# A change to a kernel

A Trainium2 kernel in raw Bass. Each change is traced through the code before it is run; then its result is given, and at the end why.

## The inputs

From the reference program:

~~~python
kernel_name = 'mk_adaln_d1_jaxref_r8_71baa8'
_drawn_inputs = setup_inputs
def setup_inputs(seed: int=0):
    np.random.seed(seed)
    _w = jnp.asarray
    def _L0_attn_setup():
        import jax, jax.numpy as jnp
        import numpy as np
        HIDDEN = 256
        KEY = 256
        EPS = 1e-05
        key = jax.random.key(seed)
        k1, k2, k3 = jax.random.split(key, 3)
        B, S = (4, 256)
        x = jax.random.normal(k1, (B, S, HIDDEN), dtype=jnp.float32)
        bq = 1.0 / np.sqrt(HIDDEN)
        qkv = jax.random.uniform(k2, (HIDDEN, KEY * 3), minval=-bq, maxval=bq, dtype=jnp.float32)
        bo = 1.0 / np.sqrt(KEY)
        o_proj = jax.random.uniform(k3, (KEY, HIDDEN), minval=-bo, maxval=bo, dtype=jnp.float32)
        gamma = jnp.ones((HIDDEN,), dtype=jnp.float32)
        beta = jnp.zeros((HIDDEN,), dtype=jnp.float32)
        return {'x': x, 'qkv': qkv, 'o_proj': o_proj, 'gamma': gamma, 'beta': beta}
    _L0_attn_in = _L0_attn_setup()
    def _L0_ffn_setup():
        import jax, jax.numpy as jnp
        import numpy as np
        TOP_K = 4
        key = jax.random.key(seed)
        ks = jax.random.split(key, 8)
        B, S, D, E, H, HS = (2, 256, 256, 16, 128, 512)
        scaled = lambda k, shape, fan: jax.random.normal(k, shape, jnp.float32) * fan ** (-0.5)
        return {'x': jax.random.normal(ks[0], (B, S, D), jnp.float32), 'w_router': scaled(ks[1], (D, E), D), 'we1': scaled(ks[2], (E, D, H), D), 'we3': scaled(ks[3], (E, D, H), D), 'we2': scaled(ks[4], (E, H, D), H), 'ws1': scaled(ks[5], (D, HS), D), 'ws3': scaled(ks[6], (D, HS), D), 'ws2': scaled(ks[7], (HS, D), HS)}
    _L0_ffn_in = _L0_ffn_setup()
    _L0_c = _w((lambda *s: np.random.randn(*s).astype(np.float32) * 0.05)(2, 256))
    _L0_wmod = _w((lambda *s: np.random.randn(*s).astype(np.float32) * 0.05)(256, 6 * 256) * 256 ** (-0.5))
    _d = {'L0_attn_x': _L0_attn_in['x'], 'L0_attn_qkv': _L0_attn_in['qkv'], 'L0_attn_o_proj': _L0_attn_in['o_proj'], 'L0_attn_gamma': _L0_attn_in['gamma'], 'L0_attn_beta': _L0_attn_in['beta'], 'L0_ffn_w_router': _L0_ffn_in['w_router'], 'L0_ffn_we1': _L0_ffn_in['we1'], 'L0_ffn_we3': _L0_ffn_in['we3'], 'L0_ffn_we2': _L0_ffn_in['we2'], 'L0_ffn_ws1': _L0_ffn_in['ws1'], 'L0_ffn_ws3': _L0_ffn_in['ws3'], 'L0_ffn_ws2': _L0_ffn_in['ws2'], 'L0_c': _L0_c, 'L0_wmod': _L0_wmod}
    _x0 = _d['L0_attn_x']
    _d['L0_attn_x'] = jax.random.normal(jax.random.fold_in(jax.random.key(seed), 1), (2, 1024, 256), dtype=_x0.dtype)
    del _x0
    return _d
def setup_inputs(seed=0):
    import zlib
    import numpy as np
    out = dict(_drawn_inputs(seed))
    spreads = {'L0_attn_gamma': (1.0, 0.6), 'L0_attn_beta': (0.0, 0.8)}
    factors = {'L0_attn_qkv': 5.127,
     'L0_attn_o_proj': 5.288,
     'L0_ffn_w_router': 3.585,
     'L0_ffn_we1': 3.366,
     'L0_ffn_we3': 3.273,
     'L0_ffn_we2': 3.227,
     'L0_ffn_ws1': 7.321,
     'L0_ffn_ws3': 6.899,
     'L0_ffn_ws2': 6.845}
    for name, (base, spread) in spreads.items():
        noise = np.random.default_rng([zlib.crc32(name.encode()), seed]).standard_normal(out[name].shape)
        drawn = base * np.exp(spread * noise) if base else spread * noise
        out[name] = jnp.asarray(drawn.astype(out[name].dtype))
    for name, factor in factors.items():
        out[name] = (out[name] * factor).astype(out[name].dtype)
    return out
~~~

## The kernel

This version passes the check below. Parts that the changes do not touch are left out, as marked.

~~~python
from contextlib import ExitStack
import concourse.bass as bass
from concourse import mybir
F32 = mybir.dt.float32
F32R = mybir.dt.float32r
I32 = mybir.dt.int32
U32 = mybir.dt.uint32
ALU = mybir.AluOpType
ACT = mybir.ActivationFunctionType
AX = mybir.AxisListType
PE_ENGINE, SP_ENGINE = mybir.EngineType.PE, mybir.EngineType.SP
P = 128
D = 256
DC = D // P
B, S = 2, 1024
T = B * S
NT = S // P
# ... lines 18 to 20 left out
H = 128
HS = 512
SH = HS // H
EX = SH + E
TB = 512
NB = T // TB
# ... lines 27 to 41 left out
CAP = T
XG_ROWS = E * CAP + P
NTL = (T * TOPK - E) // P + E + 1
NPAIR = NTL // 2
UNITS_SH = NB * SH
RING = 4
Y_ROWS = T * (1 + TOPK) + 2 * RING * P
LOADS = ((0, 4), (7, 12), (4, 7), (12, 16))
LOAD_OF = {e: n for n, (first, end) in enumerate(LOADS) for e in range(first, end)}
def tiles_of(n):
    return range(1 if n == NPAIR - 1 else 2)
def loads_of(n):
    return sum(len(tiles_of(m)) for m in range(n % RING, n + 1, RING))
def products(n):
    return sum(1 + len(tiles_of(m)) for m in range(n + 1))
HALVES = 2 * NB
ADDED_BY_POOL = HALVES - 2
KEPT = 4
TAIL = 3
def slot_of(t):
    return t if t < KEY_SLOTS else t - KEY_SLOTS
def key_runs(first, end):
    runs = []
    for t in range(first, end):
        if runs and slot_of(t) == runs[-1][1] + runs[-1][2]:
            runs[-1][2] += 1
        else:
            runs.append([t - first, slot_of(t), 1])
    return runs
def units_of(t):
    row, i = divmod(t, NT)
    first = row * UNITS + (i if i < BT else BT + 2 * (i - BT))
    return [(first + n // BT, n, min(BT, i + 1 - n)) for n in range(0, i + 1, BT)]
UNITS = BT + 2 * (NT - BT)
PT_RING = 3
def tile_of_unit(u):
    row, v = divmod(u, UNITS)
    return row * NT + (v if v < BT else BT + (v - BT) // 2)
GROUPS = ((0, 3), (3, 6), (6, 9), (9, 12), (12, 16))
NG = len(GROUPS)
def group_of(t):
    return next(g for g, (first, end) in enumerate(GROUPS) if first <= t < end)
def tiles_in(g):
    return GROUPS[g][1] - GROUPS[g][0]
SENDS = {s: 4 for s in range(8, 17)}
RANKED_AT = (6, 9, 12, 15)
def norms_of(s):
    if s < 0:
        return [[(n, t)] for n, t in ((1, s + 5), (2, s + 4)) if t >= 0]
    later = ((1, s + 4), (2, s + 3)) if s > 0 else ()
    group = [(n, t) for n, t in (*later, (3, s - 2)) if 0 <= t < TILES]
    return [group] if group else []
POWERS = {}
for _group in (g for s in range(FIRST, LAST + 2) for g in norms_of(s)):
    _count = len(set(POWERS.values())) + 1
    for _norm in _group:
        POWERS[_norm] = _count
# ... lines 99 to 105 stand in the diff
    yb = nc.dram_tensor("y_rows", (Y_ROWS, D), F32, kind="Internal").ap()
    ctx = ExitStack()
    with ctx:
        def sem(name):
            return ctx.enter_context(nc.semaphore(name))
        ORIGIN = (nc.sbuf_base + 31) // 32 * 32
        A, Bq, C, X1, HR = 0, 15360, 32768, 40960, 45056
        MISC = 49664
        free = [MISC]
        def at(name, where, shape, dt=F32):
            return nc.alloc_sbuf_tensor_at(name, list(shape), dt, offset=ORIGIN + 4 * where)
        def sb(name, shape, dt=F32):
            n = 1
            for m in shape[1:]:
                n *= m
            where = free[0]
            free[0] += (n + 7) // 8 * 8
            return at(name, where, shape, dt)
        w_raw_s = at("w_raw_shared", A, [P, SH, WX])
        w_lo_s = at("w_lo_shared", A, [P, SH, WX], F32R)
        w_hi_s = at("w_hi_shared", A + 3072, [P, SH, WX], F32R)
        w_raw_r = at("w_raw_routed", A + 6144, [P, E, WX])
        w_lo_r = at("w_lo_routed", A + 6144, [P, E, WX], F32R)
        qkv_sb = at("qkv_sb", A, [P, DC, 3 * D])
        o_sb = at("o_sb", A + 1536, [P, DC, D])
        wmod_sb = at("wmod_sb", A + 2048, [P, DC, 6 * D])
        wT_sb = at("wT_sb", A + 5120, [P, 3, DC, D])
        x_in = at("x_in", A + 6656, [P, 4, D])
        h = at("h", A + 7680, [P, 2, D])
        xn = at("xn", A + 8192, [P, 2, D])
        xf = at("xf", A + 8704, [P, 2, DC, P])
        probs = at("probs", A + 9216, [P, 2, S])
        mod_a = at("mod_a", A + 11264, [P, B, 3 * D])
        SCR = A + 13824
        gate_tmp = at("gate_tmp", SCR, [P, B, D])
        silu_b = at("silu_b", SCR + 512, [P, B, DC, P])
        mask_raw = at("mask_raw", SCR + 1280, [P, P])
        rpool = at("rpool", Bq, [P, 17408], F32R)
        w_hi_r = at("w_hi_routed", Bq + 3072, [P, E, WX], F32R)
        act_g = at("act_g", Bq + 15360, [P, KEPT, TB])
        act_t = at("act_t", HR, [P, KEPT, TB])
        assert KEPT * TB <= RING * 2 * D
        def unit(n):
            first = 2 * (n % 2) if n < AHEAD else (6, 0, 2)[(n - AHEAD) % TAIL]
            return first, (act_g if n < UNITS_SH - KEPT else act_t)[:, n % KEPT, :]
        h2T_hi = at("h2T_hi", C, [P, NB, DC, TB], F32R)
        h2T_lo = at("h2T_lo", C + 4096, [P, NB, DC, TB], F32R)
        xT_hi = at("xT_hi", C, [P, 2, 2, DC, P], F32R)
        gT_hi = at("gT_hi", C + 1024, [P, 2, 2, P], F32R)
        r_silu = at("r_silu", C + 1536, [P, 2, 2, H])
        xT_lo = at("xT_lo", C + 4096, [P, 2, 2, DC, P], F32R)
        gT_lo = at("gT_lo", C + 5120, [P, 2, 2, P], F32R)
        r_g = at("r_g", C + 5632, [P, 2, 2, H])
        x1 = at("x1", X1, [P, TILES, D])
        hrow = at("hrow", HR, [P, TILES, ROW])
        hrow_i = hrow[:].bitcast(I32)
        empty = at("empty", HR + (TILES - 1) * ROW, [P, ROW])
# ... lines 163 to 171 left out
        earlier = sb("earlier", [P, P])
# ... lines 173 to 206 left out
        before = sb("before", [P, E, BT])
# ... lines 208 to 242 left out
        ps = ctx.enter_context(nc.psum_tensor("ps", [P, 8, BANK], F32))
# ... lines 244 to 292 left out
        s_ab, s_y, s_silu, s_g, s_gated, s_shared = (sem(n) for n in (
# ... lines 294 to 297 left out
        s_rxT, s_rxhi, s_rxlo, s_rgu, s_rsilu, s_rg, s_rgT, s_rghi, s_rglo, s_rdown, s_ry = (sem("r_" + n) for n in (
            "xT", "xhi", "xlo", "gate_up", "silu", "g", "gT", "ghi", "glo", "down", "y"))
# ... lines 300 to 316 left out
        def _(sp):
# ... lines 318 to 393 left out
            for j in range(HALVES):
# ... lines 395 to 404 left out
        def _(pool):
# ... lines 406 to 502 left out
            pool.wait_ge(s_shared, UNITS_FIRST // SH)
# ... lines 504 to 508 left out
        def _(act):
# ... lines 510 to 537 left out
            nc.scalar.activation(wqk_hi, ps[:, 6, :].rearrange("p (c d) -> p c d", c=DC), ACT.Copy,
                                 scale=D ** -0.5).then_inc(s_wqk_hi, 1)
# ... lines 540 to 561 left out
            def silu_step(n):
                bank, whole = unit(n)
                act.wait_ge(s_ab, n + 1)
                if n < KEPT:
                    done(act, "vq", TILES - 1)
                elif n < UNITS_SH - KEPT:
                    act.wait_ge(s_y, n - KEPT + 1)
                nc.scalar.activation(whole, ps[:, bank, :], ACT.Silu).then_inc(s_silu, 1)
# ... lines 570 to 573 left out
            def norm2(t):
# ... lines 575 to 578 left out
                nc.scalar.activation(hrow[:, t, 0:D], x1[:, t, :], ACT.Identity, scale=rstd[:, 2, j:j + 1],
                                     bias=shift[:, 2, t % 4:t % 4 + 1]).then_inc(tl["z2"], 1)
            def norm2_cols(t):
# ... lines 582 to 585 left out
                for c in range(DC):
                    last = nc.scalar.activation(h2f[:, t % 2, c, :], ps[:, Y0, c * P:(c + 1) * P], ACT.Identity,
                                                scale=mod_cols[:, t // NT, 1, c:c + 1],
# ... lines 589 to 598 left out
            for s in range(FIRST, LAST + 1):
# ... lines 600 to 618 left out
                if s == LAST:
                    router_exp(NG - 2)
                    load_table(ACT.Silu)
                    silu_step(0)
# ... lines 623 to 625 left out
                    if s - 5 >= 0 and s < LAST:
                        norm2_rows(s - 5)
                    norm2_hi(s - 4)
                t = s + 2
                if 0 <= t < TILES:
                    at = slot_of(t) * P
                    done(act, "xT", t)
                    if t == 0:
                        act.wait_ge(s_ld_cols, 32)
                    done(act, "xlo", t - 2)
                    for c in range(DC):
                        last = nc.scalar.activation(xf[:, t % 2, c, :], ps[:, Y0, c * P:(c + 1) * P], ACT.Identity,
                                                    scale=cols[:, 0, c:c + 1], bias=cols[:, 1, c:c + 1])
                    last.then_inc(tl["xf"], 1)
                    done(act, "xf", t)
                    if t >= KEY_SLOTS:
                        done(act, "scores", NT - 1)
                    nc.scalar.activation(xnT_hi[:, :, at:at + P], xf[:, t % 2, :, :], ACT.Copy
                                         ).then_inc(tl["xhi"], 1)
                t = s
                if 0 <= t < TILES:
                    done(act, "negmax", t)
                    if t >= 2:
                        done(act, "pT", units_of(t - 2)[-1][0])
                    done(act, "rinv", t - 4)
                    nc.scalar.activation(probs[:, t % 2, 0:(t % NT + 1) * P], score_banks(t), ACT.Exp,
                                         bias=negmax[:, t % 4:t % 4 + 1],
                                         accum_out=rowsum[:, t % 4:t % 4 + 1]).then_inc(tl["exp"], 1)
                t = s + 1
                if 0 <= t < TILES:
                    done(act, "vq", t)
                    done(act, "scores", t - 2)
                    if t >= KEY_SLOTS:
                        done(act, "pv", NT - 1)
                    nc.scalar.activation(vq(V_HI, Q_HI, t), ps[:, Y1, :].rearrange("p (two x) -> p two x", two=2),
                                         ACT.Copy).then_inc(tl["vqhi"], 1)
                if s == -2:
                    wvo_split(0)
                    gate_a_copy()
                    load_table(ACT.Exp)
                t = s + 3
                if 0 <= t < TILES:
                    done(act, "shift2", t)
                    done(act, "xT", t - 2)
                    nc.scalar.activation(xn[:, t % 2, :], h[:, t % 2, :], ACT.Identity,
                                         scale=rstd[:, 1, place_of(2, t):place_of(2, t) + 1], bias=shift[:, 1, t % 4:t % 4 + 1]
                                         ).then_inc(tl["xn"], 1)
                if s - 1 in RANKED_AT and s < LAST:
                    router_exp(RANKED_AT.index(s - 1))
                if 12 <= s < 12 + SH:
                    split_shared(s - 12)
            norm2(TILES - 2)
            norm2_cols(TILES - 3)
            norm2_rows(TILES - 4)
            silu_step(1)
            norm2(TILES - 1)
            norm2_cols(TILES - 2)
            norm2_rows(TILES - 3)
# ... lines 684 to 690 stand in the diff
                    norm2_rows(TILES - 2)
                    norm2_hi(TILES - 1)
                if n == 3:
                    norm2_rows(TILES - 1)
                if n == 2:
                    router_exp(NG - 1)
                    load_table(ACT.Silu)
                for e in splits.get(n, []):
                    split_routed(e)
            def x_hi(n):
                act.wait_ge(s_rxT, n + 1)
                if n >= 2:
                    act.wait_ge(s_rgu, n - 2 + 1)
                nc.scalar.activation(xT_hi[:, n % 2].rearrange("p i c t -> p (i c t)"), ps[:, 6 + n % 2, :], ACT.Copy
                                     ).then_inc(s_rxhi, 1)
            def g_rows_hi(n):
                act.wait_ge(s_rgT, n + 1)
                if n >= 2:
                    act.wait_ge(s_rdown, n - 2 + 1)
                nc.scalar.activation(gT_hi[:, n % 2].rearrange("p i t -> p (i t)"), ps[:, 2 + n % 2, 0:2 * P],
                                     ACT.Copy).then_inc(s_rghi, 1)
            def silu_rows(n):
                act.wait_ge(s_rgu, n + 1)
                if n >= 2:
                    act.wait_ge(s_rg, products(n - 2))
                nc.scalar.activation(r_silu[:, n % 2], ps[:, n % 2, :].rearrange("p (i w) -> p i w", i=2)[:, :, 0:H],
                                     ACT.Silu).then_inc(s_rsilu, 1)
            def y_rows(n):
                r = n % RING
                act.wait_ge(s_rdown, n + 1)
                if n >= RING:
                    act.wait_ge(s_back[r], 16 * loads_of(n - RING))
# ... lines 723 to 728 stand in the diff
                if n == 0:
                    x_hi(1)
                if n + 2 < NPAIR:
                    x_hi(n + 2)
                if 0 <= n - 1 < NPAIR:
                    g_rows_hi(n - 1)
                if SPLIT_FIRST + n < E:
                    split_routed(SPLIT_FIRST + n)
                if 0 <= n - 2:
                    y_rows(n - 2)
            for n in range(AHEAD, UNITS_SH):
                silu_step(n)
        @block.vector
        def _(dve):
            nc.vector.memset(silu_b[:], 1.0).then_inc(s_ones, 1)
            dve.wait_ge(s_ones, 1)
            dve.wait_ge(s_siluc, 1)
            for b in range(B):
                for c in range(DC):
                    nc.vector.tensor_scalar(silu_b[:, b, c, :], silu_b[:, b, c, :], silu_c[:, b, c:c + 1], None,
                                            ALU.mult).then_inc(s_silub, 1)
            dve.wait_ge(s_wt_mm, 2)
            nc.vector.tensor_copy(wT_sb[:, 1, :, :], ps[:, 7, :].rearrange("p (k c) -> p k c", k=DC)
                                  ).then_inc(s_wt_d, 1)
            def modulation1(b):
                dve.wait_ge(s_mod1_mm, b + 1)
                nc.vector.tensor_copy(mod_a[:, b, 0:D], ps[:, b, 0:D]).then_inc(s_mod1, 1)
                nc.vector.tensor_scalar(mod_a[:, b, D:2 * D], ps[:, b, D:2 * D], 1.0, None, ALU.add
                                        ).then_inc(s_mod1, 1)
            gates = [0]
            def gate(dst, src, tmp):
                def then(ins):
                    gates[0] += 1
                    ins.then_inc(s_gt, 1)
                then(nc.vector.tensor_scalar(tmp, src, 0.0, 2.0, ALU.is_ge, ALU.mult))
                if src is not dst:
                    then(nc.vector.tensor_copy(dst, src))
                dve.wait_ge(s_gt, gates[0])
                then(nc.vector.scalar_tensor_tensor(out=dst, in0=dst, scalar=-1.0, in1=dst, op0=ALU.mult,
                                                    op1=ALU.max))
                dve.wait_ge(s_gt, gates[0])
                then(nc.vector.tensor_scalar(dst, dst, GATE_FLOOR, None, ALU.max))
                dve.wait_ge(s_gt, gates[0])
                return nc.vector.scalar_tensor_tensor(out=dst, in0=tmp, scalar=-1.0, in1=dst, op0=ALU.add,
                                                      op1=ALU.mult)
            def gate_a(b):
                dst = mod_a[:, b, 2 * D:3 * D]
                if b == 0:
                    dve.wait_ge(s_ga_mm, 1)
                    gate(dst, ps[:, 2, 0:D], gate_tmp[:, b, :]).then_inc(s_ga, 1)
                else:
                    dve.wait_ge(s_ga_raw, 1)
                    dve.wait_ge(s_ga, 1)
                    gate(dst, dst, gate_tmp[:, b, :]).then_inc(s_ga, 1)
            def wqk_split():
                dve.wait_ge(s_wqk_hi, 1)
                nc.vector.scalar_tensor_tensor(out=wqk_lo, in0=ps[:, 6, :].rearrange("p (c d) -> p c d", c=DC),
                                               scalar=D ** -0.5, in1=wqk_hi.bitcast(F32), op0=ALU.mult,
# ... lines 787 to 1016 left out
            def g_step(n):
                bank, whole = unit(n)
                dve.wait_ge(s_silu, n + 1)
                nc.vector.scalar_tensor_tensor(out=whole, in0=whole, scalar=1.0 / (TOPK + 1), in1=ps[:, bank + 1, :],
                                               op0=ALU.mult, op1=ALU.mult).then_inc(s_g, 1)
            def shared_out(b):
                dve.wait_ge(s_y, SH * (b + 1))
# ... lines 1024 to 1038 left out
            def add_shared(j):
                y, _ = part(j)
                dve.wait_ge(s_y, SH * (j // 2 + 1))
# ... lines 1042 to 1051 left out
            def add_last(j):
                y, _ = part(j)
                dve.wait_ge(s_yin[TOPK - 1][j // 4], 16)
                summed()
                then(nc.vector.tensor_tensor(y[:, 0], y[:, 0], y[:, TOPK - 1], ALU.add))
            def scale(j):
                y, _ = part(j)
                if j >= HALVES // 2:
                    dve.wait_ge(s_added, j - HALVES // 2 + 1)
                else:
                    summed()
                b = j // 2
                nc.vector.tensor_tensor(y[:, 0], y[:, 0],
                                        gate_b[:, b * TB // S:b * TB // S + 1, :].broadcast_to((P, BT // 2, D)),
                                        ALU.mult).then_inc(s_scaled, 1)
# ... lines 1067 to 1070 left out
            for s in range(FIRST, LAST + 1):
# ... lines 1072 to 1094 left out
                if s == LAST:
                    g_step(0)
# ... lines 1097 to 1126 left out
                if 0 <= t < TILES:
                    done(dve, "exp", t)
                    done(dve, "x1", t - 4)
                    nc.vector.reciprocal(rinv[:, t % 4:t % 4 + 1], rowsum[:, t % 4:t % 4 + 1]
                                         ).then_inc(tl["rinv"], 1)
                if 0 <= s + 1 < TILES and s != -1:
                    vq_lo(s + 1)
                if 0 <= c < TILES:
                    done(dve, "h", c)
                    stats(2, h[:, c % 2, :], c)
                t = s - 1
                if 0 <= t < TILES:
                    if t in RANKED_AT:
                        rank_read(RANKED_AT.index(t))
                    if t >= 3:
                        logits(t - 3)
                    done(dve, "rinv", t)
                    done(dve, "resid", t)
                    done(dve, "pv", t)
                    nc.vector.scalar_tensor_tensor(out=x1[:, t, :], in0=pv_out(t),
                                                   scalar=rinv[:, t % 4:t % 4 + 1], in1=x1[:, t, :],
                                                   op0=ALU.mult, op1=ALU.add).then_inc(tl["x1"], 1)
                if 0 <= c < TILES:
                    stats_end(2, c, "shift2")
                if 0 <= t < TILES:
                    done(dve, "x1", t)
                    stats(3, x1[:, t, :], t)
                if 0 <= s - 4:
                    norm2_lo(s - 4)
                if 0 <= t < TILES:
                    stats_end(3, t, "shift3")
                if s == 0:
                    modulation1(1)
                if s == 3:
                    gate_a(1)
                if s == 4:
                    wvo_gate(1)
                if s == 11:
                    gate_b_chain()
                if s in RANKED_AT:
                    route_choose(RANKED_AT.index(s))
                if s in RANKED_AT:
                    route_count(RANKED_AT.index(s))
                if s - 1 in RANKED_AT:
                    route_slots(RANKED_AT.index(s - 1))
                if 12 <= s < 12 + SH:
                    split_shared(s - 12)
            g_step(1)
            logits(TILES - 3)
            norm2_lo(TILES - 3)
            logits(TILES - 2)
            norm2_lo(TILES - 2)
            g_step(2)
            logits(TILES - 1)
            route_choose(NG - 1)
            route_count(NG - 1)
            g_step(3)
            rank_read(NG - 1)
# ... lines 1185 to 1191 stand in the diff
                if n == 5:
                    route_places()
                if n == 6:
                    route_tables()
                    route_marks()
                for e in splits.get(n, []):
                    split_routed(e)
            def x_lo_rows(n):
                dve.wait_ge(s_rxhi, n + 1)
                nc.vector.tensor_tensor(xT_lo[:, n % 2].rearrange("p i c t -> p (i c t)"), ps[:, 6 + n % 2, :],
                                        xT_hi[:, n % 2].rearrange("p i c t -> p (i c t)").bitcast(F32), ALU.subtract
                                        ).then_inc(s_rxlo, 1)
            def g_rows_lo(n):
                dve.wait_ge(s_rghi, n + 1)
                nc.vector.tensor_tensor(gT_lo[:, n % 2].rearrange("p i t -> p (i t)"), ps[:, 2 + n % 2, 0:2 * P],
                                        gT_hi[:, n % 2].rearrange("p i t -> p (i t)").bitcast(F32), ALU.subtract
                                        ).then_inc(s_rglo, 1)
            def g_rows(n):
                dve.wait_ge(s_rsilu, n + 1)
                dve.wait_ge(s_ends[n % RING], 16 * loads_of(n))
                if n >= 2:
                    dve.wait_ge(s_rgT, n - 2 + 1)
                of = slice(2 * n, 2 * n + len(tiles_of(n)))
                nc.vector.tensor_tensor(dest[:, of], ends[:, n % RING, 0:len(tiles_of(n)), 0].bitcast(I32),
                                        aside[:, 0, of], ALU.max).then_inc(s_rg, 1)
                for i in tiles_of(n):
                    nc.vector.scalar_tensor_tensor(out=r_g[:, n % 2, i, :], in0=r_silu[:, n % 2, i, :],
                                                   scalar=ends[:, n % RING, i, 1:2],
                                                   in1=ps[:, n % 2, i * D + H:(i + 1) * D], op0=ALU.mult,
# ... lines 1221 to 1226 stand in the diff
                if n == 0:
                    x_lo_rows(1)
                if n + 2 < NPAIR:
                    x_lo_rows(n + 2)
                if 0 <= n - 1:
                    g_rows_lo(n - 1)
                if SPLIT_FIRST + n < E:
                    split_routed(SPLIT_FIRST + n)
            add_place(1, 0)
            g_step(AHEAD)
            add_place(1, 1)
            g_step(AHEAD + 1)
# ... lines 1239 to 1249 stand in the diff
                add_shared(j)
                scale(j)
            for j in range(HALVES - 2, HALVES):
                add_shared(j)
            for j in range(HALVES - 2, HALVES):
                scale(j)
                finish(j)
        @block.tensor
        def _(pe):
            def split3(dst, w, x_, first, last):
                nc.tensor.matmul(dst, w[0], x_[0], start=first, stop=False)
                nc.tensor.matmul(dst, w[0], x_[1], start=False, stop=False)
                return nc.tensor.matmul(dst, w[1], x_[0], start=False, stop=last)
            def modulation(dst, n0, n1, b):
                for c in range(DC):
                    last = nc.tensor.matmul(dst, silu_b[:, b, c, :], wmod_sb[:, c, n0:n1], start=(c == 0),
                                            stop=(c == DC - 1))
                return last
            pe.wait_ge(s_silub, 2)
            pe.wait_ge(s_ld_wmod[0], 16)
            modulation(ps[:, 0, :], 0, 2 * D, 0).then_inc(s_mod1_mm, 1)
            pe.wait_ge(s_const, 5)
            pe.wait_ge(s_ld_qkv, 16)
            for m, bank in ((0, 6), (1, 7), (2, 5)):
                for k in range(DC):
                    for c in range(DC):
                        last = nc.tensor.transpose(ps[:, bank, k * D + c * P:k * D + (c + 1) * P],
                                                   qkv_sb[:, c, m * D + k * P:m * D + (k + 1) * P], ident[:])
                last.then_inc(s_wt_mm, 1)
            pe.wait_ge(s_wt_a, 1)
            pe.wait_ge(s_wt_d, 1)
            for c in range(DC):
                for k in range(DC):
                    last = nc.tensor.matmul(ps[:, 6, c * D:(c + 1) * D], wT_sb[:, 0, k, c * P:(c + 1) * P],
                                            wT_sb[:, 1, k, :], start=(k == 0), stop=(k == DC - 1))
            last.then_inc(s_wqk_mm, 1)
            pe.wait_ge(s_ld_wmod[1], 16)
            modulation(ps[:, 2, 0:D], 2 * D, 3 * D, 0).then_inc(s_ga_mm, 1)
            pe.wait_ge(s_wt_a, 2)
            pe.wait_ge(s_ld_o, 16)
            for c in range(DC):
                for k in range(DC):
                    last = nc.tensor.matmul(ps[:, 7, c * D:(c + 1) * D], wT_sb[:, 2, k, c * P:(c + 1) * P],
                                            o_sb[:, k, :], start=(k == 0), stop=(k == DC - 1))
            last.then_inc(s_wvo_mm, 1)
            def modulation1():
                pe.wait_ge(s_silub, 4)
                modulation(ps[:, 1, :], 0, 2 * D, 1).then_inc(s_mod1_mm, 1)
            def gate_a():
                modulation(ps[:, 3, 0:D], 2 * D, 3 * D, 1).then_inc(s_ga_mm, 1)
            def modulation2():
                pe.wait_ge(s_ld_wmod[2], 16)
                for half in range(2):
                    for m in range(DC):
                        n0 = (3 + half) * D + m * P
                        for c in range(DC):
                            last = nc.tensor.matmul(ps[:, 4, (half * DC + m) * B:(half * DC + m + 1) * B],
# ... lines 1307 to 1349 left out
            def gate_up(n, parts=(0, 1)):
                b, e = divmod(n, SH)
                pe.wait_ge(s_wlo_s, min(e, n) + 1)
                if n == 1:
                    done(pe, "exp", TILES - 1)
                elif 2 <= n < AHEAD:
                    pe.wait_ge(s_g, n - 2 + 1)
                elif n >= AHEAD + TAIL:
                    pe.wait_ge(s_g, n - TAIL + 1)
                for part_ in parts:
                    bank, to = unit(n)[0] + part_, (w1_at, w3_at)[part_]
                    if n == 0 and to is w3_at:
                        done(pe, "x1", TILES - 2)
                    for c in range(DC):
                        cols_ = slice(to(c), to(c) + H)
                        last = split3(ps[:, bank, :], (w_hi_s[:, e, cols_], w_lo_s[:, e, cols_]),
                                      (h2T_hi[:, b, c, :], h2T_lo[:, b, c, :]), c == 0, c == DC - 1)
                if 1 in parts:
                    last.then_inc(s_ab, 1)
            def down(n):
                b, e = divmod(n, SH)
                pe.wait_ge(s_g, n + 1)
                if e == 0 and 0 < b < NB - 1:
                    pe.wait_ge(s_shared, b)
                if n == UNITS_FIRST:
                    pe.wait_ge(s_ry, NPAIR)
                if e == 0 and b == NB - 1:
                    pe.wait_ge(s_g, max(m for m in range(UNITS_SH) if unit(m)[0] == LAST_ROWS) + 1)
                for j in range(BT):
                    to = ps[:, (LAST_ROWS if b == NB - 1 else 4) + j // 2, j % 2 * D:(j % 2 + 1) * D]
                    tok = slice(j * P, (j + 1) * P)
                    last = nc.tensor.matmul(to, unit(n)[1][:, tok], w_raw_s[:, e, W2:WX],
                                            start=(e == 0 and j % 2 == 0), stop=(e == SH - 1), skip_group_check=True)
                last.then_inc(s_y, 1)
            for s in range(FIRST, LAST + 1):
# ... lines 1385 to 1438 left out
                    if t == 0:
                        pe.wait_ge(s_wqk_lo, 1)
                    for c in range(DC):
                        last = nc.tensor.transpose(ps[:, Y0, c * P:(c + 1) * P], xn[:, t % 2, c * P:(c + 1) * P],
                                                   ident[:])
                    last.then_inc(tl["xT"], 1)
                t = s + 1
                if 0 <= t < TILES:
                    done(pe, "xlo", t)
                    done(pe, "vqlo", t - 1)
                    if t % NT == 0:
                        pe.wait_ge(s_wvo_lo, t // NT + 1)
                    tok = slice(slot_of(t) * P, (slot_of(t) + 1) * P)
                    for c in range(DC):
                        split3(ps[:, Y1, 0:D], (xnT_hi[:, c, tok], xnT_lo[:, c, tok]),
                               (wvo_hi[:, t // NT, c, :], wvo_lo[:, t // NT, c, :]), c == 0, c == DC - 1)
                    for m in range(DC):
                        for c in range(DC):
                            last = split3(ps[:, Y1, D + m * P:D + (m + 1) * P],
                                          (wqk_hi[:, c, m * P:(m + 1) * P], wqk_lo[:, c, m * P:(m + 1) * P]),
                                          (xnT_hi[:, c, tok], xnT_lo[:, c, tok]), c == 0, c == DC - 1)
                    last.then_inc(tl["vq"], 1)
                if s == LAST:
                    gate_up(1)
                    transpose_back(s - 3)
                t = s - 1
                if 0 <= t < TILES:
                    done(pe, "x1", t - 2)
                    if t == 0:
                        pe.wait_ge(s_mod1, 4)
                    if t == 1:
                        pe.wait_ge(s_ga_raw, 1)
                    if t >= 3:
                        logits(t - 3, pv_side(t, LG_AT, E))
                    row0, i = t // NT * NT, t % NT
                    for u, first, n in units_of(t):
                        done(pe, "ptlo", u)
                        for j in range(n):
                            slot = slot_of(row0 + first + j)
                            last = split3(pv_out(t),
                                          [m[:, u % PT_RING, j * P:(j + 1) * P] for m in (pT_hi, pT_lo)],
                                          [m[:, slot, :] for m in (v_hi, v_lo)],
                                          first + j == 0, first + j == i)
                    if t in RANKED_AT:
                        g = RANKED_AT.index(t)
                        last = rank(g, pv_side(t, RANK_AT, tiles_in(g) * E))
                    last.then_inc(tl["pv"], 1)
                if 0 <= s - 3 and s < LAST:
                    transpose_back(s - 3)
                if s == LAST - 1:
                    done(pe, "exp", TILES - 2)
                    gate_up(0)
            def last_logits(t):
                done(pe, "x1", TILES - 1)
                done(pe, "lg", t - 1)
                logits(t, ps[:, Y1, LG_AT + (t - (TILES - 4)) * E:LG_AT + (t - (TILES - 4) + 1) * E]
                       ).then_inc(s_lg_mm, 1)
# ... lines 1496 to 1502 stand in the diff
                    transpose_back(TILES - 1)
                    down(1)
                    last_logits(TILES - 1)
                if n == 3:
                    transpose_back(TILES)
                if n == 4:
                    done(pe, "lg", TILES - 1)
                    tile_places()
                    rank(NG - 1, ps[:, Y1, RANK_AT:RANK_AT + tiles_in(NG - 1) * E]).then_inc(s_rank_mm, 1)
                if n == 7:
                    done(pe, "h2row", TILES - 1)
                    tile_values()
                if 4 <= n < UNITS_FIRST + 2:
                    down(n - 2)
            HELD = 24
            expert = [nc.alloc_register(PE_ENGINE, f"expert{n}") for n in range(2 * HELD)]
            def load_experts(first, end, to):
                pe.load(expert[2 * to:2 * (to + end - first)], places[0:1, 2 * NTL + 2 * first:2 * NTL + 2 * end])
            def experts_of(n):
                return [pe.snap(expert[2 * (n % HELD) + i], min_val=0, max_val=E - 1) for i in range(2)]
            def row(w, e, first, end):
                return w[:, bass.ds(e, 1), first:end].rearrange("p a w -> p (a w)")
            def rows_back(n):
                pe.wait_ge(s_xs[n % RING], 16 * loads_of(n))
                if n >= 2:
                    pe.wait_ge(s_rxlo, n - 2 + 1)
                else:
                    pe.wait_ge(s_places, 3)
                for i in tiles_of(n):
                    for c in range(DC):
                        last = nc.tensor.transpose(ps[:, 6 + n % 2, (i * DC + c) * P:(i * DC + c + 1) * P],
                                                   xs[:, n % RING, i, c * P:(c + 1) * P], ident[:])
                last.then_inc(s_rxT, 1)
            def rows_gate_up(n, of):
                pe.wait_ge(s_rxlo, n + 1)
# ... lines 1538 to 1544 stand in the diff
                elif SPLIT_FIRST < 2 * n + 2 <= E:
                    pe.wait_ge(s_wlo_r, 2 * n + 2)
                for i in tiles_of(n):
                    for c in range(DC):
                        last = split3(ps[:, n % 2, i * D:(i + 1) * D],
                                      (xT_hi[:, n % 2, i, c, :], xT_lo[:, n % 2, i, c, :]),
                                      (row(w_hi_r, of[i], c * D, (c + 1) * D), row(w_lo_r, of[i], c * D, (c + 1) * D)),
                                      c == 0, c == DC - 1)
                last.then_inc(s_rgu, 1)
            def g_back(n):
                pe.wait_ge(s_rg, products(n))
                if n >= 2:
                    pe.wait_ge(s_rglo, n - 2 + 1)
                else:
                    pe.wait_ge(s_g, AHEAD)
                for i in tiles_of(n):
                    last = nc.tensor.transpose(ps[:, 2 + n % 2, i * P:(i + 1) * P], r_g[:, n % 2, i, :], ident[:])
                last.then_inc(s_rgT, 1)
            def rows_down(n, of):
                pe.wait_ge(s_rglo, n + 1)
                if n >= 2:
                    pe.wait_ge(s_ry, n - 2 + 1)
                else:
                    pe.wait_ge(s_shared, UNITS_FIRST // SH)
                for i in tiles_of(n):
                    last = split3(ps[:, 4 + n % 2, i * D:(i + 1) * D], (gT_hi[:, n % 2, i, :], gT_lo[:, n % 2, i, :]),
                                  (row(w_hi_r, of[i], W2, WX), row(w_lo_r, of[i], W2, WX)), True, True)
                last.then_inc(s_rdown, 1)
# ... lines 1573 to 1579 stand in the diff
                if done_pairs > 0 and done_pairs % 8 == 0 and HELD + done_pairs <= NPAIR:
                    load_experts(HELD + done_pairs - 8, HELD + done_pairs, done_pairs - 8)
                if n < NPAIR:
                    of[n] = experts_of(n)
                    rows_gate_up(n, of[n])
                if n == 0:
                    rows_back(1)
                if n + 2 < NPAIR:
                    rows_back(n + 2)
                if n == NPAIR:
                    gate_up(AHEAD, (0,))
                if n == NPAIR + 1:
                    gate_up(AHEAD, (1,))
                if 0 <= n - 1 < NPAIR:
                    g_back(n - 1)
                if 0 <= n - 2:
                    rows_down(n - 2, of[n - 2])
            for n in range(AHEAD + 1, UNITS_SH):
                gate_up(n)
                if n - 4 >= UNITS_FIRST:
                    down(n - 4)
            for n in range(UNITS_SH - 4, UNITS_SH):
                down(n)
_INS = ['L0_attn_x', 'L0_attn_qkv', 'L0_attn_o_proj', 'L0_attn_gamma', 'L0_attn_beta', 'L0_ffn_w_router',
        'L0_ffn_we1', 'L0_ffn_we3', 'L0_ffn_we2', 'L0_ffn_ws1', 'L0_ffn_ws3', 'L0_ffn_ws2', 'L0_c', 'L0_wmod']
_OUTS = [((B, S, D), 'float32')]
def kernel(**inputs):
    import numpy as _np
    import concourse.bacc as _bacc
    from concourse import mybir as _mybir
    from concourse.bass_utils import run_bass_kernel_spmd as _run
    nc = _bacc.Bacc("TRN2", target_bir_lowering=False, num_devices=1)
    arrays, args = {}, []
    for name in _INS:
        a = _np.ascontiguousarray(inputs[name])
        arrays[f"in_{name}_dram"] = a
        args.append(nc.dram_tensor(f"in_{name}_dram", a.shape, _mybir.dt.from_np(a.dtype), kind="ExternalInput").ap())
    for i, (shape, dtype) in enumerate(_OUTS):
        dt = _mybir.dt.from_np(_np.dtype(dtype))
        args.append(nc.dram_tensor(f"out_{i}_dram", shape, dt, kind="ExternalOutput").ap())
    adaln_block(nc, *args)
    r = _run(nc, [arrays], core_ids=[0])
    return r.results[0]["out_0_dram"]
~~~

## The check

Each version is built for the chip and then run in the instruction-level simulator with its race detector on. The run must end, and the outputs must be finite and agree with the reference within bounds. A version can fail by a data race, a semaphore race, a deadlock, NaN or inf, wrong values, a read of memory that it has not written, or a refusal by the build. The simulator fills memory that was never written with NaN and refuses most reads of bytes that still belong to an earlier tile. The race detector takes semaphore waits and drains, with what follows from them, as order. Queue order serves between TensorE's matmuls and transposes, except in the row-tile case below; on another engine it does not order a compute instruction's write after an earlier compute instruction's read, whatever the distance. It also counts as data races, when nothing orders them, two engines on one PSUM bank and 32-partition quadrant, reads included; two matmuls from different row tiles of one tiling mode into one bank and quadrant; and two Pool instructions in which different Q7 cores both read or both write the same 16 partitions, the cores being counted from each operand's start partition. A wait on an engine's compute instruction covers its earlier compute instructions. Most reads of SBUF or PSUM bytes last written under another tensor's name are refused, padding included.

## Change 1, to the kernel above

~~~diff
--- before.py
+++ after.py
@@ -99,7 +99,7 @@
 def place_of(n, t):
     return (t + n - 1) % 4
 UNITS_FIRST = 8
-AHEAD = 11
+AHEAD = 12
 SPLIT_FIRST = 10
 def adaln_block(nc, x, qkv, o_proj, gamma, beta, w_router, we1, we3, we2, ws1, ws3, ws2, c_in, wmod, out):
     xg = nc.dram_tensor("xg_rows", (XG_ROWS, ROW), F32, kind="Internal").ap()
@@ -684,7 +684,7 @@
             norm2_hi(TILES - 3)
             norm2_hi(TILES - 2)
             splits = {3: [0, 1], 4: [2, 3], 5: [4, 5], 6: [6], 7: [7], 8: [8], 9: [9]}
-            for n in range(2, AHEAD):
+            for n in range(2, AHEAD - 1):
                 silu_step(n)
                 if n == 2:
                     norm2_cols(TILES - 1)
@@ -723,6 +723,7 @@
                 nc.scalar.activation(y_sb[:, r].rearrange("p i d -> p (i d)"), ps[:, 4 + n % 2, :], ACT.Copy
                                      ).then_inc(s_ry, 1)
             x_hi(0)
+            silu_step(AHEAD - 1)
             for n in range(NPAIR + 2):
                 if n < NPAIR:
                     silu_rows(n)
@@ -1185,7 +1186,7 @@
             route_slots(NG - 1)
             norm2_lo(TILES - 1)
             splits = {4: [0, 1], 5: [2, 3], 6: [4, 5], 7: [6, 7], 8: [8], 9: [9]}
-            for n in range(SH, AHEAD):
+            for n in range(SH, AHEAD - 1):
                 g_step(n)
                 if n == SH + 1:
                     shared_out(0)
@@ -1221,6 +1222,7 @@
                                                    op1=ALU.mult).then_inc(s_rg, 1)
             x_lo_rows(0)
             shared_out(UNITS_FIRST // SH - 1)
+            g_step(AHEAD - 1)
             for n in range(NPAIR + 1):
                 if n < NPAIR:
                     g_rows(n)
@@ -1239,11 +1241,11 @@
             add_place(2, 0)
             add_place(2, 1)
             g_step(AHEAD + 2)
-            for n, halves in ((AHEAD + 3, (0, 1)), (AHEAD + 4, (2, 3))):
-                for j in halves:
-                    add_last(j)
-                    scale(j)
-                g_step(n)
+            for j in range(HALVES // 2):
+                if j == 2:
+                    g_step(AHEAD + 3)
+                add_last(j)
+                scale(j)
             for j in range(HALVES // 2, HALVES):
                 add_last(j)
             for j in range(HALVES // 2, HALVES - 2):
@@ -1496,7 +1498,7 @@
             transpose_back(TILES - 2)
             down(0)
             last_logits(TILES - 3)
-            for n in range(2, AHEAD):
+            for n in range(2, AHEAD - 1):
                 gate_up(n)
                 if n == 2:
                     last_logits(TILES - 2)
@@ -1538,7 +1540,7 @@
                 if n >= 2:
                     pe.wait_ge(s_rg, products(n - 2))
                 else:
-                    pe.wait_ge(s_g, AHEAD)
+                    pe.wait_ge(s_g, max(m for m in range(AHEAD) if unit(m)[0] == 0) + 1)
                 if n == 0:
                     pe.wait_ge(s_whi_r, SPLIT_FIRST)
                     pe.wait_ge(s_wlo_r, SPLIT_FIRST)
@@ -1573,7 +1575,9 @@
             pe.wait_ge(s_places, 3)
             for first in range(0, HELD, 8):
                 load_experts(first, first + 8, first)
+            gate_up(AHEAD - 1, (0,))
             rows_back(0)
+            gate_up(AHEAD - 1, (1,))
             of = {}
             for n in range(NPAIR + 2):
                 done_pairs = n - 2
~~~

### Trace

1. The hunks in order.
 - `AHEAD` goes 11 to 12. This alters `unit(n)` and every expression in `AHEAD`, including lines outside the diff.
 - ACT: the first silu loop becomes `range(2, AHEAD - 1)`, and `silu_step(AHEAD - 1)` is added after `x_hi(0)`.
 - DVE: the `g_step` loop becomes `range(SH, AHEAD - 1)`, and `g_step(AHEAD - 1)` follows `shared_out(UNITS_FIRST // SH - 1)`.
 - DVE tail: `g_step(AHEAD + 4)` goes, and `g_step(AHEAD + 3)` sits before `add_last(2)`.
 - PE: the loop becomes `range(2, AHEAD - 1)`.
 - `rows_gate_up`: the `s_g` bound for n < 2 becomes a max over units on bank 0.
 - PE: `gate_up(AHEAD - 1)` is issued in two parts around `rows_back(0)`.

2. Unit map. T = 2048, TB = 512, NB = 4, SH = 4, UNITS_SH = 16. Before, units 0..10 used first bank 0 or 2, and 11..15 used 6, 0, 2, 6, 0. After, unit 11 uses `2 * (11 % 2)` = 2 (banks 2 and 3), and 12..15 use 6, 0, 2, 6. The buffer of unit 11 stays `act_g[:, 3, :]`, since `n < UNITS_SH - KEPT` = 12.

3. First loops. `range(2, AHEAD - 1)` is `range(2, 11)`, the same trips 2..10 as before, and DVE's `range(SH, AHEAD - 1)` keeps trips 4..10, so nothing is lost on ACT, DVE or PE there. PE's `if 4 <= n < UNITS_FIRST + 2: down(n - 2)` runs for n = 4..9, giving down(2)..down(7). With down(0) and down(1) printed nearby, units 0..7 are down and `s_y` reaches 8.

4. Can the early unit 11 overwrite something? `gate_up(11)` satisfies `2 <= n < AHEAD` and waits `s_g` >= 10, so unit 9, the last user of banks 2 and 3, has been read. `silu_step(11)` waits `s_ab` >= 12 and `s_y` >= 8, so down(7) has read slot 3 of `act_g`. `g_step(11)` waits `s_silu` >= 12. These lines close it.

5. Do the three engines block each other around unit 11? PE issues part 0, then `rows_back(0)`, which lets `x_hi(0)` pass, then part 1, which raises `s_ab` to 12. ACT does `x_hi(0)` first, then `silu_step(11)`. DVE does `x_lo_rows(0)`, `shared_out(1)` (needs `s_y` >= 8, present), then `g_step(11)`. `rows_gate_up(0)` needs `s_rxlo` 1. No cycle appears.

6. The changed bound. `max(m ... unit(m)[0] == 0) + 1` over m < 12 gives m = 10, so 11: unit 10 on banks 0 and 1 has been read. `g_back(0)` and `g_back(1)`, which write banks 2 and 3, wait `s_g` >= `AHEAD` = 12, so unit 11 is consumed first. Both bounds are sufficient.

7. DVE tail. `g_step(AHEAD)`, `+1`, `+2` are units 12, 13, 14, and `g_step(AHEAD + 3)` is 15. Removing `AHEAD + 4` = 16 is right. ACT's `range(AHEAD, UNITS_SH)` gives silu 12..15. Each of 0..15 occurs once on both engines.

8. PE tail, which the diff does not edit: `for n in range(AHEAD + 1, UNITS_SH): gate_up(n)` with `if n - 4 >= UNITS_FIRST: down(n - 4)`. Before, n = 12..15 gave down(8), down(9), down(10), down(11). Now n = 13, 14, 15 gives down(9), down(10), down(11). The final loop `range(UNITS_SH - 4, UNITS_SH)` gives down(12)..down(15). Is down(8) issued elsewhere? Step 3 ends at down(7), and the pair loop has only `load_experts`, `experts_of`, `gate_up(AHEAD, ...)`, `rows_back`, `rows_gate_up`, `g_back` and `rows_down`. Every PE line from the end of the s loop onward is printed. Unit 8's down projection is therefore never issued.

9. What went with down(8). It is the unit where `if n == UNITS_FIRST: pe.wait_ge(s_ry, NPAIR)` holds. It also carries `wait_ge(s_shared, 2)` and the `start=(e == 0 and j % 2 == 0)` matmuls of block b = 2. The `s_shared` wait is repeated by `rows_down(0)` and `rows_down(1)` with `UNITS_FIRST // SH` = 2. The `s_ry` wait has no other copy on PE at its full value: the last `rows_down(NPAIR - 1)` only waits `s_ry` >= NPAIR - 2.

10. Consequence in PSUM. `rows_down` writes banks `4 + n % 2`, and ACT's `y_rows(n)` reads the same bank into `y_sb`, incrementing `s_ry`. After `rows_down(NPAIR - 1)` PE does `gate_up(13)`: it is neither below `AHEAD` nor >= `AHEAD + TAIL` = 15, so its only wait is `s_wlo_s`. Then `down(9)` has b = 2, e = 1: it waits only `s_g` >= 10, met long before, and writes banks 4 and 5 for j = 0..3. Is `y_rows(NPAIR - 1)`, or `y_rows(NPAIR - 2)`, ordered before it? Their increments raise `s_ry` to NPAIR and NPAIR - 1, and no PE wait reaches those values. No `s_g` value up to 10 comes after them. So a PE write and an ACT read meet on one bank and quadrant without order. The Trainium skill's PSUM page asks for a semaphore between two engines on the same bank and quadrant. Elapsed time (gate_up(13) comes between) may separate them, but it is not an order.

11. Further consequences. With no start, `down(9)` adds onto the routed rows left in banks 4 and 5, and block 2 lacks unit 8, so its values would be wrong. `s_y` ends at 15. `add_shared(6)` and `add_shared(7)` wait `SH * (6 // 2 + 1)` = 16, so DVE would stop there for ever. That wait sits at the end of the DVE queue, after `down(9)` in the run: `add_shared(4)` needs `s_y` >= 12, first reached at down(12).

12. Remaining place: `down(12)` waits for the last unit on `LAST_ROWS`, whose value is left out. Units 14 and 15 both have their `g_step` before the first late `add_shared`, so either value can be met.

13. Ranking. The lost down(8) has two certain effects: the unordered bank 4/5 access at `down(9)`, and the hang at `add_shared(6)` with `s_y` at 15. The race is met earlier, and the detector judges order rather than elapsed time, so a data race is the forecast. The hang is the alternative if the race were not reported at once.

Verdict before the run: it fails with a data race (chance of passing: 2 in 100).

### Result

The version failed with a data race.

~~~text
PsumBankConflict: PSUM bank conflict (core 0): Activation READ(ps) and the earlier PE WRITE(ps) both use PSUM bank 4, partitions 0-31, and nothing orders them: the earlier instruction is PE instruction #2106 and engine Activation is only synchronized with PE instructions through #2083.
Prior Instruction I-10062 :  PE Matmult out=[dt.float32@ps_set+2304:[[4096, 128], [1, 256]]] in=[dt.float32@w_raw_shared_49_set+1280:[[3072, 128], [1, 256]], dt.float32@act_g_69_set+640:[[2048, 128], [1, 128]]] start_tensor_calc=False stop_tensor_calc=False tile_size=(128, 128) tile_position=(0, 0) 
Current Instruction I-3567 : ACT Activation wait:S[y_sent2]>=288 out=[dt.float32@y_sb_83_set+1024:[[2048, 128], [1, 512]]] in=[dt.float32@ps_set+2048:[[4096, 128], [1, 512]], 0, 1, 0] func=ActivationFunctionType.Copy  update:S[r_y]++1
~~~

## Trying a fix

Steps 8 to 10 found it: `w_raw_shared` +1280 and `act_g` +640 identify `down(9)`, j = 1, in PSUM bank 4; `y_sb` +1024, `y_sent2` >= 288 identify `y_rows(NPAIR - 2)`. Reissuing `down(8)` before the tail loop restores `s_ry`, the block's start and its sixteenth `s_y`.

~~~diff
--- before.py
+++ after.py
@@ -1599,4 +1599,5 @@
                 if 0 <= n - 2:
                     rows_down(n - 2, of[n - 2])
+            down(UNITS_FIRST)
             for n in range(AHEAD + 1, UNITS_SH):
                 gate_up(n)
~~~

`down(8)` waits for `s_ry` at NPAIR, so every `y_rows` read precedes the writes to banks 4 and 5; its start matmuls open block 2, and `s_y` can reach 16. ACT reaches `y_rows(NPAIR - 1)` before `silu_step(12)`, so the wait needs nothing later from PE. The remaining risk is the left-out `LAST_ROWS` or another left-out wait that the race hid; the printed bank and slot reuse is ordered, so passing is likely. Chance of passing: 90 in 100.

The patched version passed the check.

The run confirms that issuing `down(8)` again removes the reported race and that the outputs agree; it was not run on a chip. The patch cures the fault. Before the change a whole `gate_up` stood between the pair loop and the `s_ry` wait; now `gate_up(13)` queues behind that wait, which it does not need. A call placed after `gate_up(13)` and before `down(9)` would avoid that. Equating 288 with NPAIR - 2 assumes that the left-out `TOPK` and `E` are 4 and 16, as `TOP_K` and `E` are in the printed inputs.

## Why change 1 failed

The check's rule decides: two engines on one PSUM bank and 32-partition quadrant need an order, reads included, and a wait orders the instructions behind the increments that it counts, with what precedes those in order. Before the change the tail's first trip, n = 12, issued `down(8)`, and its wait for `s_ry` >= NPAIR protected every later `down` in block 2. With `AHEAD` at 12 the tail starts at n = 13, so that call and its wait are gone, and `down(9)` writes bank 4 with no order against the read in `y_rows(NPAIR - 2)`.

A chip would be harmed too: rows could be overwritten before being copied, and `s_y` stops at 15 while DVE waits for 16 (not run).

The trace in hindsight. Steps 8 to 10 decided it.

Step 11 is partly false: "adds onto the routed rows left in banks 4 and 5". Each `split3(..., True, True)` in `rows_down` clears the whole bank's bits. So in bank 4 (two tiles) columns 0 to 255 are overwritten and 256 to 511 are added to; in bank 5 (one tile) 0 to 255 are added to and 256 to 511 overwritten. The values are still wrong.

The hang with `s_y` at 15 recounts correctly but was not run; the patched version issues all 16 downs, so it has neither fault. Step 12 turned on the left-out `LAST_ROWS`; the passing run settles that doubt for the simulator.

To carry over. When a constant that bounds a software-pipelined loop changes, list every index issued by the unedited loops derived from it; a skipped trip loses both its work and any wait guarded by that index.
